# Startup order across the Pool, Activation and Vector queues: first x load, bias preparation, last third of V, and placement of the linear weights

A Trainium2 kernel in raw Bass, reviewed for correctness before it was run.

## The reference

~~~python
import numpy as np
import jax
import jax.numpy as jnp
def _softmax(x, axis=-1):
    return jax.nn.softmax(x, axis=axis)
def _gelu(x):
    return jax.nn.gelu(x, approximate=True)
def _silu(x):
    return jax.nn.silu(x)
def _sigmoid(x):
    return jax.nn.sigmoid(x)
def _layernorm(x, axis=-1, eps=1e-05):
    m = jnp.mean(x, axis=axis, keepdims=True)
    v = jnp.var(x, axis=axis, keepdims=True)
    return (x - m) / jnp.sqrt(v + eps)
def _scatter_add(tgt, idx, src, axis=0):
    return tgt.at[idx].add(src)
def _segment_sum(src, seg, n):
    return jax.ops.segment_sum(src, seg, n)
kernel_name = 'mk_rec_standalone_d1_rec_r8_546657'
def setup_inputs(seed: int=0):
    np.random.seed(seed)
    _w = jnp.asarray
    def _rec_inputs():
        import jax
        import jax.numpy as jnp
        _rk = jax.random.key(seed)
        r_x = jax.random.randint(jax.random.fold_in(_rk, 1), (512, 6250), 0, 2, jnp.int32)
        return r_x
    r_x = _rec_inputs()
    def _L0_rec_setup():
        import jax, jax.numpy as jnp
        import numpy as np
        B, VOCAB, F = (512, 6250, 64)
        key = jax.random.key(seed)
        k1, k2 = jax.random.split(key, 2)
        x = jax.random.randint(k1, (B, VOCAB), 0, 2, dtype=jnp.int32)
        V = jax.random.normal(k2, (VOCAB, F), dtype=jnp.float32) * 0.05
        bias = jnp.zeros((VOCAB, 1), dtype=jnp.float32)
        g_bias = jnp.zeros((), dtype=jnp.float32)
        return {'x': x, 'V': V, 'bias': bias, 'g_bias': g_bias}
    _L0_rec_all = _L0_rec_setup()
    _L0_rec_in = {k: v for k, v in _L0_rec_all.items() if k in ('V', 'bias', 'g_bias')}
    del _L0_rec_all
    return {'r_x': r_x, 'L0_rec_V': _L0_rec_in['V'], 'L0_rec_bias': _L0_rec_in['bias'], 'L0_rec_g_bias': _L0_rec_in['g_bias']}
def reference(r_x, L0_rec_V, L0_rec_bias, L0_rec_g_bias):
    import jax
    import jax.numpy as jnp
    def _L0_rec_ref(x, V, bias, g_bias):
        import jax, jax.numpy as jnp
        import numpy as np
        B, VOCAB, F = (512, 6250, 64)
        xf = x.astype(V.dtype)
        xv = xf @ V
        sum_sq = jnp.sum(xv * xv, axis=-1)
        sq_sum = xf @ jnp.sum(V * V, axis=-1)
        second_order = 0.5 * (sum_sq - sq_sum)
        linear = g_bias + xf @ bias
        return linear + second_order[:, None]
    y = _L0_rec_ref(r_x, L0_rec_V, L0_rec_bias, L0_rec_g_bias)
    return y
_drawn_inputs = setup_inputs
def setup_inputs(seed=0):
    import zlib
    import numpy as np
    out = dict(_drawn_inputs(seed))
    spreads = {'L0_rec_bias': (0.0, 0.1)}
    factors = {}
    for name, (base, spread) in spreads.items():
        noise = np.random.default_rng([zlib.crc32(name.encode()), seed]).standard_normal(out[name].shape)
        drawn = base * np.exp(spread * noise) if base else spread * noise
        out[name] = jnp.asarray(drawn.astype(out[name].dtype))
    for name, factor in factors.items():
        out[name] = (out[name] * factor).astype(out[name].dtype)
    return out
~~~

## The kernel before

This version passed the check below.

~~~python
import concourse.bass as bass
from concourse import mybir
from contextlib import ExitStack
def factorization_machine(nc, x, V, bias, g_bias, out):
    fp32 = mybir.dt.float32
    bf16 = mybir.dt.bfloat16
    fp8 = mybir.dt.float8e4
    i32 = mybir.dt.int32
    u32 = mybir.dt.uint32
    ALU = mybir.AluOpType
    ACT = mybir.ActivationFunctionType
    AX = mybir.AxisListType
    B, K = x.shape
    F = V.shape[1]
    P = 128
    S = 32
    QUAD = 4
    W = QUAD * S
    NQ = P // S
    T = B // P
    GT = P // S
    G = B // S
    NC = -(-K // P)
    ND = NC // QUAD
    Q = NC * S
    QW = Q // QUAD
    OVER = NQ * Q - K
    START = [i * Q for i in range(NQ - 1)] + [K - Q]
    assert NC == QUAD * ND + 1 and OVER < S and T == QUAD
    E = F + 1
    PARTS = 3
    STRIDE = F + 2
    TOP_BITS = 0xC0C0C0C0
    PAIR = 2
    J = PAIR * QUAD
    W2 = PAIR * W
    NS = ND // PAIR
    HALF = ND // 2
    PIECES = [(t, 0, ND) for t in range(T - 2)] + [(T - 2, 0, HALF), (T - 2, HALF, ND), (T - 1, 0, 6), (T - 1, 6, 10), (T - 1, 10, ND)]
    FIRST_PIECE = list(range(T - 1)) + [T]
    TURNS = []
    for k, (t, d0, d1) in enumerate(PIECES):
        cuts = [0, 1, 3] if (t, d0) == (T - 1, 0) else list(range(d0 // PAIR, d1 // PAIR, 3)) + [d1 // PAIR]
        for s, end in zip(cuts, cuts[1:]):
            TURNS += [(k, t, s, end, [h]) for h in range(PAIR)]
    LAST_TURN = [max(u for u, turn in enumerate(TURNS) if turn[1] == t) for t in range(T)]
    ODD_BEHIND = LAST_TURN[:T - 1] + [LAST_TURN[T - 2] + 4]
    V_LOADS = [(0, 4), (4, 8), (8, 12)]
    CHECKS = [(t, 0, ND, [t]) for t in range(T - 2)] + [(T - 2, 0, HALF, [T - 2]), (T - 2, HALF, ND, [T - 1]), (T - 1, 0, 6, [T]), (T - 1, 10, ND, [T + 2])]
    CHECKED = sum(W * (d1 - d0) + (S if d0 == 0 else 0) for _, d0, d1, _ in CHECKS)
    NP = ND // 2
    NL = len(V_LOADS)
    def chunks(d0, d1):
        return QUAD * d0, QUAD * d1 + (d1 == ND)
    ctx = ExitStack()
    with ctx:
        def sb(name, shape, dt):
            return ctx.enter_context(nc.sbuf_tensor(name, shape, dt))
        def ps(name, shape):
            return ctx.enter_context(nc.psum_tensor(name, shape, fp32))
        def sem(name):
            return ctx.enter_context(nc.semaphore(name))
        x_all = sb("x_all", [P, G * Q], i32)
        x_words = x_all[:, 0:G * QW].bitcast(u32).rearrange("p (t g w) -> p t g w", t=T, g=GT)
        x_turned = x_all[:, G * QW:G * QW + T * ND * P].bitcast(u32).rearrange("p (t d b) -> p t d b", t=T, d=ND)
        x_in = x_all[:, :].rearrange("p (g l) -> p g l", g=G)
        odd_cast = sb("odd_cast", [P, T, GT, S], bf16)
        odd_turned = sb("odd_turned", [P, T, GT, S], bf16)
        v_in = sb("v_in", [P, NC, F], fp32)
        v_rest = sb("v_rest", [P, NC, F], fp32)
        v_sq = sb("v_sq", [P, NC, F], fp32)
        wall = sb("wall", [P, NC, PARTS, STRIDE], bf16)
        bias_in = sb("bias_in", [P, W2], fp32)
        bias_turned = sb("bias_turned", [P, J, S], fp32)
        bias_odd = sb("bias_odd", [P, S], fp32)
        w_sum = sb("w_sum", [P, NC], fp32)
        w_all = sb("w_all", [P, NC], fp32)
        w_rest = sb("w_rest", [P, NC], fp32)
        ones = sb("ones", [P, P], fp32)
        g_in = sb("g_in", [1, PARTS, E], fp32)
        table_in = sb("table_in", [P, 1], fp32)
        xv = sb("xv", [P, T, E], fp32)
        xv_sq = sb("xv_sq", [P, F], fp32)
        y_sb = sb("y_sb", [P, T], fp32)
        seen = sb("seen", [P, GT * S * PAIR], u32)
        seen_any = sb("seen_any", [P, 1], fp32)
        minus_half = sb("minus_half", [P, 1], fp32)
        from_half = sb("from_half", [P, len(CHECKS)], fp32)
        general = sb("general", [1, 1], i32)
        scratch = v_sq[:, :, :].rearrange("p n f -> p (n f)")
        gen_float = scratch[:, 0:B].rearrange("p (g c) -> p g c", g=G)
        gen_turned = scratch[:, B:2 * B]
        gen_weights = scratch[:, 2 * B:2 * B + E]
        gen_sum = scratch[:, 3 * B:3 * B + T * E]
        squares = scratch.bitcast(bf16).rearrange("p (g l) -> p g l", g=GT)
        xv_ps = [ps(f"xv_ps{t}", [P, PARTS, E]) for t in range(T)]
        foreign_ps = ps("foreign_ps", [1, 1])
        gen_ps = ps("gen_ps", [P, T * E])
        g_ps = ps("g_ps", [P, 1])
        x_landed = [sem(f"x_landed{k}") for k in range(len(PIECES))]
        v_landed = [sem(f"v_landed{n}") for n in range(NL)]
        odd_landed = sem("odd_landed")
        bias_landed = sem("bias_landed")
        g_landed = sem("g_landed")
        bias_cleared = sem("bias_cleared")
        overlap_cleared = sem("overlap_cleared")
        bias_cut = sem("bias_cut")
        g_cleared = sem("g_cleared")
        consts_set = sem("consts_set")
        table_loaded = sem("table_loaded")
        bias_turned_ready = sem("bias_turned_ready")
        high_placed = sem("high_placed")
        rest_ready = sem("rest_ready")
        mid_placed = sem("mid_placed")
        low_placed = sem("low_placed")
        v_squared = sem("v_squared")
        v_summed = sem("v_summed")
        w_ready = sem("w_ready")
        w_rest_ready = sem("w_rest_ready")
        w_placed = sem("w_placed")
        odd_cast_ready = sem("odd_cast_ready")
        odd_turned_ready = sem("odd_turned_ready")
        x_turned_ready = sem("x_turned_ready")
        x_seen = sem("x_seen")
        masked = sem("masked")
        multiplied = sem("multiplied")
        xv_ready = sem("xv_ready")
        y_ready = sem("y_ready")
        seen_ready = sem("seen_ready")
        half_squared = sem("half_squared")
        foreign_summed = sem("foreign_summed")
        general_ready = sem("general_ready")
        out_done = sem("out_done")
        gen_x_landed = sem("gen_x_landed")
        gen_float_ready = sem("gen_float_ready")
        gen_turned_ready = sem("gen_turned_ready")
        gen_weights_ready = sem("gen_weights_ready")
        gen_multiplied = sem("gen_multiplied")
        gen_added = sem("gen_added")
        g_spread = sem("g_spread")
        g_added = sem("g_added")
        V_COUNT = 16 * NQ
        def load_v(queue, n, quarters):
            d0, d1 = V_LOADS[n]
            for i in quarters:
                queue.dma_start(
                    v_in[S * i:S * i + S, QUAD * d0:QUAD * d1, :].rearrange("c (s j) f -> c s (j f)", j=J),
                    V[START[i] + S + d0 * W:START[i] + S + d1 * W, :].rearrange("(s c j) f -> c s (j f)", c=S, j=J)
                ).then_inc(v_landed[n], 16)
        def load_odd(queue):
            for i in range(NQ):
                queue.dma_start(v_in[S * i:S * i + S, NC - 1, :], V[START[i]:START[i] + S, :]).then_inc(odd_landed, 16)
        def load_bias(queue):
            queue.dma_start(bias_in[0:1, W2 - S:W2], bias[0:S, :].rearrange("l o -> o l")).then_inc(bias_landed, 16)
            queue.dma_start(bias_in[1:1 + NS, :], bias[S:Q, :].rearrange("(s l) o -> s (l o)", l=W2)
                            ).then_inc(bias_landed, 16)
            for i in range(1, NQ):
                queue.dma_start(bias_in[S * i:S * i + 1 + NS, :],
                                bias[START[i] + S - W2:START[i] + Q, :].rearrange("(s l) o -> s (l o)", l=W2)
                                ).then_inc(bias_landed, 16)
        def load_x(queue, k, quarters=range(NQ)):
            t, d0, d1 = PIECES[k]
            lo, hi = (S + d0 * W if d0 else 0), S + d1 * W
            rows = x.rearrange("(g r m) l -> m r g l", r=S, m=T)[t]
            for i in quarters:
                queue.dma_start(x_words[S * i:S * i + S, t, :, lo // QUAD:hi // QUAD].bitcast(fp8),
                                rows[:, :, START[i] + lo:START[i] + hi]).then_inc(x_landed[k], 16)
        def gen_steps(loop, step):
            with loop(0, NS) as s:
                for j in range(J):
                    step(s * J + j, x_in[:, :, bass.ds(s * W2 + S, W2)].rearrange("p g (c j) -> p j g c", j=J)[:, j],
                         s * J + j)
            step(NC - 1, x_in[:, :, 0:S], NC - 1)
        def halves(words):
            return words.bitcast(bf16).rearrange("p (e h) -> p h e", h=2)[:, 1]
        def v_part(tile, n):
            a, b = chunks(2 * n, 2 * n + 2)
            return tile[:, a:b, :]
        def upper(tile, n):
            a, b = chunks(2 * n, 2 * n + 2)
            return tile[:, a:b, :].bitcast(bf16).rearrange("p n (f h) -> p h n f", h=2)[:, 1]
        def placed(n, part):
            a, b = chunks(2 * n, 2 * n + 2)
            return wall[:, a:b, part, 0:F]
        block = ctx.enter_context(nc.Block())
        @block.sync
        def _(sp):
            for n in range(NL):
                load_v(sp, n, (0, 1))
            load_odd(sp)
            sp.wait_ge(g_cleared, 1)
            sp.dma_start(g_in[:, 0, F:E], g_bias.rearrange("(a b) -> a b", b=1)).then_inc(g_landed, 16)
            y_out = out.rearrange("(p m) o -> p (m o)", m=T)
            sp.wait_ge(y_ready, T)
            sp.dma_start(y_out, y_sb[:, :]).then_inc(out_done, 16)
            sp.wait_ge(general_ready, 1)
            with sp.If(sp.value_load(general[0:1, 0:1], min_val=0, max_val=1) > 0):
                for m in range(T):
                    rows = x.rearrange("(g r m) l -> m r g l", r=S, m=T)[m]
                    for i in range(NQ):
                        sp.dma_start(x_in[S * i:S * i + S, GT * m:GT * m + GT, :],
                                     rows[:, :, START[i]:START[i] + Q]).then_inc(gen_x_landed, 16)
                sp.wait_ge(y_ready, 2 * T)
                sp.dma_start(y_out, y_sb[:, :]).then_inc(out_done, 16)
                sp.wait_ge(out_done, 32)
            sp.wait_ge(out_done, 16)
        @block.gpsimd
        def _(pool):
            def place_low(n):
                pool.wait_ge(rest_ready, n + 1)
                nc.gpsimd.tensor_tensor(placed(n, 2), v_part(v_rest, n), upper(v_rest, n), ALU.subtract
                                        ).then_inc(low_placed, 1)
            def cast_odd(t):
                pool.wait_ge(x_landed[FIRST_PIECE[t]], 16 * NQ)
                nc.gpsimd.tensor_copy(odd_cast[:, t, :, :], x_words[:, t, :, 0:S // QUAD].bitcast(fp8)).then_inc(odd_cast_ready, 1)
            pool.wait_ge(bias_cleared, 1)
            load_bias(pool)
            load_x(pool, 0)
            place_low(0)
            place_low(1)
            load_x(pool, 1)
            place_low(2)
            place_low(3)
            load_x(pool, 2)
            place_low(4)
            place_low(5)
            cast_odd(0)
            load_x(pool, 3)
            cast_odd(1)
            load_x(pool, 4)
            load_x(pool, 5)
            load_x(pool, 6)
            cast_odd(2)
            cast_odd(3)
        @block.scalar
        def _(act):
            for n in range(NL):
                load_v(act, n, (2, 3))
            act.wait_ge(consts_set, 2)
            nc.scalar.activation(table_in[:, :], ones[:, 0:1], ACT.Square).then_inc(table_loaded, 1)
            def square_and_place_high(n):
                act.wait_ge(v_landed[n // 2], V_COUNT)
                if n == NP - 1:
                    act.wait_ge(overlap_cleared, 1)
                nc.scalar.activation(v_part(v_sq, n), v_part(v_in, n), ACT.Square).then_inc(v_squared, 1)
                nc.scalar.copy(placed(n, 0), upper(v_in, n)).then_inc(high_placed, 1)
            def place_mid(n):
                act.wait_ge(rest_ready, n + 1)
                nc.scalar.copy(placed(n, 1), upper(v_rest, n)).then_inc(mid_placed, 1)
            def place_w(n):
                a, b = chunks(*V_LOADS[n])
                act.wait_ge(w_ready, n + 1 + (n == NL - 1))
                nc.scalar.copy(wall[:, a:b, 0, F], halves(w_all[:, a:b])).then_inc(w_placed, 1)
                act.wait_ge(w_rest_ready, n + 1)
                nc.scalar.copy(wall[:, a:b, 1, F], halves(w_rest[:, a:b])).then_inc(w_placed, 1)
            def check(n):
                t, d0, d1, pieces = CHECKS[n]
                lo, hi = (S + d0 * W if d0 else 0), S + d1 * W
                for k in pieces:
                    act.wait_ge(x_landed[k], 16 * NQ)
                if n:
                    act.wait_ge(half_squared, n)
                nc.scalar.activation(squares[:, :, lo:hi], x_words[:, t, :, lo // QUAD:hi // QUAD].bitcast(fp8), ACT.Square,
                                     bias=minus_half[:, 0:1], accum_out=from_half[:, n:n + 1]).then_inc(half_squared, 1)
            for n in range(NL):
                square_and_place_high(2 * n)
                square_and_place_high(2 * n + 1)
                place_mid(2 * n)
                place_mid(2 * n + 1)
                if n == 1:
                    place_w(0)
                if n:
                    place_w(n)
            act.wait_ge(v_summed, NP)
            for n in range(len(CHECKS)):
                check(n)
            act.wait_ge(general_ready, 1)
            with act.If(act.value_load(general[0:1, 0:1], min_val=0, max_val=1) > 0):
                def step(n, entries, chunk):
                    act.wait_ge(gen_turned_ready, n + 1)
                    nc.scalar.copy(gen_float, entries).then_inc(gen_float_ready, 1)
                act.wait_ge(gen_x_landed, 16 * NQ * T)
                gen_steps(act.Fori, step)
        @block.vector
        def _(dve):
            nc.vector.memset(bias_in[:, :], 0.0).then_inc(bias_cleared, 1)
            nc.vector.memset(ones[:, :], 1.0).then_inc(consts_set, 1)
            nc.vector.memset(minus_half[:, :], -0.5).then_inc(consts_set, 1)
            nc.vector.memset(g_in[:, :, :], 0.0).then_inc(g_cleared, 1)
            def keep_rest(n):
                dve.wait_ge(v_landed[n // 2], V_COUNT)
                if n == NP - 1:
                    dve.wait_ge(overlap_cleared, 1)
                nc.vector.tensor_tensor(v_part(v_rest, n), v_part(v_in, n), upper(v_in, n), ALU.subtract
                                        ).then_inc(rest_ready, 1)
            def sum_squares(n):
                a, b = chunks(2 * n, 2 * n + 2)
                dve.wait_ge(v_squared, n + 1)
                nc.vector.tensor_reduce(w_sum[:, a:b], v_sq[:, a:b, :], AX.X, ALU.add).then_inc(v_summed, 1)
            def weigh(n):
                d0, d1 = V_LOADS[n]
                a, b = chunks(d0, d1)
                if n == 0:
                    dve.wait_ge(bias_turned_ready, 2)
                quads = slice(QUAD * d0, QUAD * d1)
                dve.wait_ge(v_summed, 2 * n + 2)
                if n == NL - 1:
                    nc.vector.scalar_tensor_tensor(w_all[:, NC - 1:NC], w_sum[:, NC - 1:NC], -0.5, bias_odd[:, 0:1],
                                                   ALU.mult, ALU.add).then_inc(w_ready, 1)
                nc.vector.scalar_tensor_tensor(w_all[:, quads].rearrange("p (s j) -> p s j", j=J),
                                               w_sum[:, quads].rearrange("p (s j) -> p s j", j=J), -0.5,
                                               bias_turned[:, :, 1 + d0 // PAIR:1 + d1 // PAIR].rearrange("p j s -> p s j"),
                                               ALU.mult, ALU.add).then_inc(w_ready, 1)
                dve.wait_ge(w_ready, n + 1 + (n == NL - 1))
                nc.vector.tensor_tensor(w_rest[:, a:b], w_all[:, a:b], halves(w_all[:, a:b]), ALU.subtract
                                        ).then_inc(w_rest_ready, 1)
                dve.wait_ge(w_rest_ready, n + 1)
                nc.vector.tensor_tensor(wall[:, a:b, 2, F], w_rest[:, a:b], halves(w_rest[:, a:b]), ALU.subtract
                                        ).then_inc(w_placed, 1)
            def part_words(t, s0, s1):
                return x_words[:, t, :, (S + s0 * W2) // QUAD:(S + s1 * W2) // QUAD]
            def turn(u):
                k, t, s0, s1, words = TURNS[u]
                dve.wait_ge(x_landed[k], 16 * NQ)
                turned = x_turned[:, t, PAIR * s0:PAIR * s1, :].rearrange("p (s d) (g r) -> p d s g r", d=PAIR, r=S)
                entries = part_words(t, s0, s1).rearrange("p g (s c d) -> p d s g c", c=S, d=PAIR)
                nc.vector.transpose(turned[:, words[0]], entries[:, words[0]]).then_inc(x_turned_ready, 1)
            def turn_odd(t):
                dve.wait_ge(odd_cast_ready, t + 1)
                nc.vector.transpose(odd_turned[:, t, :, :], odd_cast[:, t, :, :]).then_inc(odd_turned_ready, 1)
            def combine(t):
                dve.wait_ge(multiplied, t + 1)
                nc.vector.tensor_reduce(xv[:, t, :], xv_ps[t][:, :, :].rearrange("p k e -> p e k"), AX.X, ALU.add
                                        ).then_inc(xv_ready, 1)
                dve.wait_ge(xv_ready, t + 1)
                if t:
                    dve.wait_ge(y_ready, t)
                nc.vector.tensor_tensor_reduce(xv_sq[:, :], xv[:, t, 0:F], xv[:, t, 0:F], 0.5, xv[:, t, F:E],
                                               ALU.mult, ALU.add, y_sb[:, t:t + 1]).then_inc(y_ready, 1)
            last_quarter = S * (NQ - 1)
            keep_rest(0)
            keep_rest(1)
            sum_squares(0)
            sum_squares(1)
            keep_rest(2)
            keep_rest(3)
            sum_squares(2)
            sum_squares(3)
            dve.wait_ge(bias_landed, 16 * (NQ + 1))
            nc.vector.memset(bias_in[last_quarter:last_quarter + 1, W2 - S:W2 - S + OVER], 0.0
                             ).then_inc(bias_cut, 1)
            dve.wait_ge(bias_cut, 1)
            nc.vector.transpose(bias_odd[:, :], bias_in[:, W2 - S:W2]).then_inc(bias_turned_ready, 1)
            nc.vector.transpose(bias_turned[:, :, :], bias_in[:, :].rearrange("p (c j) -> p j c", j=J)
                                ).then_inc(bias_turned_ready, 1)
            weigh(0)
            weigh(1)
            dve.wait_ge(odd_landed, 16 * NQ)
            nc.vector.memset(v_in[last_quarter:last_quarter + OVER, NC - 1, :], 0.0).then_inc(overlap_cleared, 1)
            keep_rest(4)
            keep_rest(5)
            sum_squares(4)
            sum_squares(5)
            weigh(2)
            for t in range(T - 1):
                first = 4 * t
                turn(first)
                turn(first + 1)
                turn(first + 2)
                turn(first + 3)
                turn_odd(t)
                if t:
                    combine(t - 1)
            first = 4 * (T - 1)
            for u in range(first, first + 4):
                turn(u)
            turn_odd(T - 1)
            combine(T - 2)
            turn(first + 4)
            turn(first + 5)
            groups = seen[:, :].rearrange("p (g c) -> p g c", g=GT)
            nc.vector.tensor_tensor(groups, part_words(T - 1, 3, 4), part_words(T - 1, 4, 5), ALU.bitwise_or).then_inc(x_seen, 1)
            turn(first + 6)
            turn(first + 7)
            dve.wait_ge(x_seen, 1)
            nc.vector.tensor_scalar(seen[:, :], seen[:, :], TOP_BITS, None, ALU.bitwise_and).then_inc(masked, 1)
            dve.wait_ge(masked, 1)
            nc.vector.tensor_reduce(seen_any[:, :], seen[:, :], AX.X, ALU.max).then_inc(seen_ready, 1)
            combine(T - 1)
            dve.wait_ge(foreign_summed, 1)
            nc.vector.tensor_scalar(general[0:1, 0:1], foreign_ps[0:1, 0:1], 0.25 * P * GT * CHECKED, None, ALU.not_equal
                                    ).then_inc(general_ready, 1)
            dve.wait_ge(general_ready, 1)
            with dve.If(dve.value_load(general[0:1, 0:1], min_val=0, max_val=1) > 0):
                dve.sem_inc(gen_turned_ready, 1)
                nc.vector.memset(gen_sum, 0.0).then_inc(gen_added, 1)
                dve.wait_ge(gen_added, 1)
                def step(n, entries, chunk):
                    dve.wait_ge(gen_float_ready, n + 1)
                    nc.vector.transpose(gen_turned.rearrange("p (g r) -> p g r", g=G),
                                        gen_float).then_inc(gen_turned_ready, 1)
                    nc.vector.tensor_copy(gen_weights[:, 0:F], v_in[:, bass.ds(chunk, 1), :].rearrange("p n f -> p (n f)")
                                          ).then_inc(gen_weights_ready, 1)
                    nc.vector.tensor_copy(gen_weights[:, F:E], w_all[:, bass.ds(chunk, 1)]).then_inc(gen_weights_ready, 1)
                    dve.wait_ge(gen_multiplied, n + 1)
                    nc.vector.tensor_tensor(gen_sum, gen_sum, gen_ps[:, :], ALU.add).then_inc(gen_added, 1)
                    dve.wait_ge(gen_added, n + 2)
                gen_steps(dve.Fori, step)
                dve.wait_ge(g_spread, 1)
                dve.wait_ge(out_done, 16)
                sums = gen_sum.rearrange("p (t e) -> p t e", t=T)
                nc.vector.tensor_scalar(sums[:, :, F], sums[:, :, F], g_ps[:, 0:1], None, ALU.add).then_inc(g_added, 1)
                dve.wait_ge(g_added, 1)
                for t in range(T):
                    dve.wait_ge(y_ready, T + t)
                    nc.vector.tensor_tensor_reduce(xv_sq[:, :], sums[:, t, 0:F], sums[:, t, 0:F], 0.5, sums[:, t, F:E],
                                                   ALU.mult, ALU.add, y_sb[:, t:t + 1]).then_inc(y_ready, 1)
        @block.tensor
        def _(pe):
            pe.wait_ge(consts_set, 2)
            pe.wait_ge(g_landed, 16)
            nc.tensor.matmul(g_ps[:, 0:1], ones[0:1, :], g_in[0:1, 0, F:E], start=True, stop=True).then_inc(g_spread, 1)
            for t in range(T):
                nc.tensor.matmul(xv_ps[t][:, :, :], ones[0:1, :], g_in[0:1, :, :], start=True, stop=False)
            for u, (k, t, s0, s1, words) in enumerate(TURNS):
                if t == 0:
                    pe.wait_ge(high_placed, s1)
                    pe.wait_ge(mid_placed, s1)
                    pe.wait_ge(low_placed, s1)
                    pe.wait_ge(w_placed, PARTS * -(-s1 // 2))
                pe.wait_ge(x_turned_ready, u + 1)
                for d in [PAIR * s + word for s in range(s0, s1) for word in words]:
                    rows = x_turned[:, t, d, :].bitcast(fp8).rearrange("p (b q) -> p q b", q=QUAD)
                    for q in range(QUAD):
                        last = nc.tensor.matmul(xv_ps[t][:, :, :], rows[:, q, :], wall[:, QUAD * d + q, :, 0:E],
                                                start=False, stop=(u == LAST_TURN[T - 1] and d == ND - 1 and q == QUAD - 1))
                if u == ODD_BEHIND[t]:
                    pe.wait_ge(odd_turned_ready, t + 1)
                    last = nc.tensor.matmul(xv_ps[t][:, :, :], odd_turned[:, t, :, :].rearrange("p g r -> p (g r)"),
                                     wall[:, NC - 1, :, 0:E], start=False, stop=(t < T - 1))
                if u == LAST_TURN[t]:
                    last.then_inc(multiplied, 1)
            pe.wait_ge(seen_ready, 1)
            nc.tensor.matmul(foreign_ps[0:1, 0:1], seen_any[:, :], ones[:, 0:1], start=True, stop=False)
            for n in range(len(CHECKS)):
                pe.wait_ge(half_squared, n + 1)
                last = nc.tensor.matmul(foreign_ps[0:1, 0:1], from_half[:, n:n + 1], ones[:, 0:1], start=False,
                                        stop=(n == len(CHECKS) - 1))
            last.then_inc(foreign_summed, 1)
            pe.wait_ge(general_ready, 1)
            with pe.If(pe.value_load(general[0:1, 0:1], min_val=0, max_val=1) > 0):
                def step(n, entries, chunk):
                    pe.wait_ge(gen_turned_ready, n + 2)
                    pe.wait_ge(gen_weights_ready, n * 2 + 2)
                    pe.wait_ge(gen_added, n + 1)
                    for t in range(T):
                        last = nc.tensor.matmul(gen_ps[:, t * E:t * E + E], gen_turned[:, t * P:t * P + P], gen_weights,
                                                start=True, stop=True)
                    last.then_inc(gen_multiplied, 1)
                with pe.Fori(0, NC) as n:
                    step(n, None, None)
_INS = ['r_x', 'L0_rec_V', 'L0_rec_bias', 'L0_rec_g_bias']
_OUTS = [((512, 1), 'float32')]
def kernel(**inputs):
    import numpy as _np
    import concourse.bacc as _bacc
    from concourse import mybir as _mybir
    from concourse.bass_utils import run_bass_kernel_spmd as _run
    nc = _bacc.Bacc("TRN2", target_bir_lowering=False, num_devices=1)
    arrays, args = {}, []
    for name in _INS:
        a = _np.ascontiguousarray(inputs[name])
        arrays[f"in_{name}_dram"] = a
        args.append(nc.dram_tensor(f"in_{name}_dram", a.shape, _mybir.dt.from_np(a.dtype), kind="ExternalInput").ap())
    for i, (shape, dtype) in enumerate(_OUTS):
        dt = _mybir.dt.from_np(_np.dtype(dtype))
        args.append(nc.dram_tensor(f"out_{i}_dram", shape, dt, kind="ExternalOutput").ap())
    factorization_machine(nc, *args)
    r = _run(nc, [arrays], core_ids=[0])
    got = tuple(r.results[0][f"out_{i}_dram"] for i in range(len(_OUTS)))
    return got[0]
~~~

## The change

The change reorders startup so that the large x transfer begins at once and no engine stalls on the small bias load. Pool issues the first x piece before it waits for the cleared bias tile. Vector finishes the residuals and row sums of all of V before it touches the bias, and then weighs the three parts back to back. Scalar squares and places all of V first and copies the linear-weight column into `wall` at the end, when the weights are ready.

~~~diff
--- before.py
+++ after.py
@@ -212,11 +212,11 @@
                                         ).then_inc(low_placed, 1)
             def cast_odd(t):
                 pool.wait_ge(x_landed[FIRST_PIECE[t]], 16 * NQ)
                 nc.gpsimd.tensor_copy(odd_cast[:, t, :, :], x_words[:, t, :, 0:S // QUAD].bitcast(fp8)).then_inc(odd_cast_ready, 1)
+            load_x(pool, 0)
             pool.wait_ge(bias_cleared, 1)
             load_bias(pool)
-            load_x(pool, 0)
             place_low(0)
             place_low(1)
             load_x(pool, 1)
             place_low(2)
@@ -266,12 +266,10 @@
                 square_and_place_high(2 * n)
                 square_and_place_high(2 * n + 1)
                 place_mid(2 * n)
                 place_mid(2 * n + 1)
-                if n == 1:
-                    place_w(0)
-                if n:
-                    place_w(n)
+            for n in range(NL):
+                place_w(n)
             act.wait_ge(v_summed, NP)
             for n in range(len(CHECKS)):
                 check(n)
             act.wait_ge(general_ready, 1)
@@ -345,8 +343,14 @@
             keep_rest(2)
             keep_rest(3)
             sum_squares(2)
             sum_squares(3)
+            dve.wait_ge(odd_landed, 16 * NQ)
+            nc.vector.memset(v_in[last_quarter:last_quarter + OVER, NC - 1, :], 0.0).then_inc(overlap_cleared, 1)
+            keep_rest(4)
+            keep_rest(5)
+            sum_squares(4)
+            sum_squares(5)
             dve.wait_ge(bias_landed, 16 * (NQ + 1))
             nc.vector.memset(bias_in[last_quarter:last_quarter + 1, W2 - S:W2 - S + OVER], 0.0
                              ).then_inc(bias_cut, 1)
             dve.wait_ge(bias_cut, 1)
@@ -354,14 +358,8 @@
             nc.vector.transpose(bias_turned[:, :, :], bias_in[:, :].rearrange("p (c j) -> p j c", j=J)
                                 ).then_inc(bias_turned_ready, 1)
             weigh(0)
             weigh(1)
-            dve.wait_ge(odd_landed, 16 * NQ)
-            nc.vector.memset(v_in[last_quarter:last_quarter + OVER, NC - 1, :], 0.0).then_inc(overlap_cleared, 1)
-            keep_rest(4)
-            keep_rest(5)
-            sum_squares(4)
-            sum_squares(5)
             weigh(2)
             for t in range(T - 1):
                 first = 4 * t
                 turn(first)
~~~

## The check

The check is the build for the chip, then a run in the instruction-level simulator with its race detector on. The run must end, and the outputs must be finite and agree with the reference within bounds. The ways it can end:

A. it passes
B. a data race: two accesses to the same memory (SBUF, PSUM or DRAM) that nothing orders, a PSUM bank conflict among them
C. a semaphore race: a wait that different increments can meet, or an increment or clear that is not ordered with a wait and can change what the wait sees
D. deadlock or hang: instructions wait on each other for ever, whether the build finds the cycle, the simulator stops, or the run times out
E. NaN or inf turns up in an output or on the way
F. wrong values: finite, but they differ from the reference by more than the check allows
G. a read of memory that was never written or still holds another tile's data, or an access out of bounds
H. the build refuses the kernel: no space, an operand or instruction that the hardware rules do not allow, or a check of the builder such as low-precision accumulation
I. the chip stops the program with an error

## The review, before the run

**Pool.** `load_x(pool, 0)` writes only `x_words` and signals `x_landed[0]`, and nothing used it earlier. `load_bias` still follows `pool.wait_ge(bias_cleared, 1)`, so the memset of `bias_in` stays ordered before the DMAs. Safe.

**Overlap clearing.** The memset of `v_in[..., NC - 1, :]` still follows `odd_landed` at 64. `keep_rest(5)` and `square_and_place_high(5)` both wait for `overlap_cleared`. `keep_rest(4)` touches chunks 32 to 39 only. Safe.

**Deadlock.** Scalar's main loop now waits only on `v_landed`, `overlap_cleared` and `rest_ready`. Vector's `sum_squares(5)` needs `v_squared` at 6, which Scalar reaches without any weight. The bias part needs `bias_landed` at 80, which depends only on Pool's early instructions. `place_w(2)` needs `w_ready` at 4, and Vector gives exactly four. There is no cycle.

**Scratch reuse.** `squares` aliases `v_sq`. `check` still comes after `act.wait_ge(v_summed, NP)`. Safe.

**Bias tiles.** `bias_cut` and `bias_turned_ready` keep their waits. `weigh(n)` reads `w_sum` after `v_summed` reaches 2n+2. Shapes, dtypes and arithmetic are unchanged, so the numerics do not move.

**`w_placed`.** This place deserves the least trust. Two engines increment it: Scalar twice in each `place_w(n)`, and Vector once at the end of each `weigh(n)`, nine in all. PE waits with `pe.wait_ge(w_placed, PARTS * -(-s1 // 2))`.

With K = 6250, NC is 49, ND is 12 and NS is 6. The turns of t = 0 have cuts 0, 3, 6, so the thresholds are 6 for u = 0 and 1, and 9 for u = 2 and 3. Nine is the full total and is exact. Six is meant to be `weigh(0)`, `weigh(1)`, `place_w(0)` and `place_w(1)`, that is, two from Vector and four from Scalar.

In the old order that set was forced. `weigh(2)` waits for `v_summed` at 6, hence `v_squared` at 6. Scalar issued `square_and_place_high(5)` after `place_w(0)` and `place_w(1)`. Vector's third increment could therefore only be the seventh or later.

In the new order all six squares precede every `place_w`. `weigh(0)`, `weigh(1)` and `weigh(2)` run back to back and wait for nothing that Scalar's weight copies produce. Six can now be reached as 2 + 4 or as 3 + 3. In the second case the last copy of `place_w(1)`, `wall[:, 16:32, 1, F]`, is not yet counted.

PE's next wait, `x_turned_ready` at u + 1, does not help. The turns follow `weigh(2)` on Vector, so it proves Vector's three increments and nothing about Scalar's weight copies. The other waits at s1 = 3 cover only columns 0 to F-1.

Turn 0 multiplies d = 0, 2, 4, and d = 4 reads chunks 16 to 19 over `0:E`, column F included. It reads bytes that Scalar may still be writing.

The margin is thin. Vector needs about ten small operations to reach its third increment. Scalar needs four copies with a fixed cost near 200 ns each, by the Trainium skill's "VectorE: DVE Perf Modes" cycle table. Neither order is guaranteed. Even if this run orders them well and the values are right, a detector that reasons about semaphore counts sees one threshold met by either `weigh(2)` or `place_w(1)`.

**Other semaphores.** `v_landed`, `odd_landed`, `bias_landed` and `x_landed` are waited on at full totals. `high_placed`, `mid_placed`, `low_placed`, `w_ready`, `w_rest_ready` and `x_turned_ready` each have one in-order producer.

The fault is most naturally reported on the wait itself. The second possibility is a report on the unordered write and read of `wall`.

A 0.12, B 0.21, C 0.60, D 0.02, E 0.01, F 0.02, G 0.01, H 0.005, I 0.005.

Forecast: C

## The result

The version failed with a semaphore race.

~~~text
SemaphoreRace: DVE (I-391) increments semaphore 128:w_placed from 7 to 8 and is not ordered after PE (I-677)'s wait for it >= 6, which can be met by Activation (I-198) (incremented it to 1), Activation (I-200) (incremented it to 3), Activation (I-202) (incremented it to 4), Activation (I-204) (incremented it to 6) and also by Activation (I-198) (incremented it to 1), Activation (I-200) (incremented it to 3), Activation (I-202) (incremented it to 4) and this update: on hardware the wait may pass after either.
~~~

## The repair

A later version passed the same check. Against the failing version:

~~~diff
--- before.py
+++ after.py
@@ -118,6 +118,7 @@
         w_ready = sem("w_ready")
         w_rest_ready = sem("w_rest_ready")
         w_placed = sem("w_placed")
+        w_low_placed = sem("w_low_placed")
         odd_cast_ready = sem("odd_cast_ready")
         odd_turned_ready = sem("odd_turned_ready")
         x_turned_ready = sem("x_turned_ready")
@@ -314,7 +315,7 @@
                                         ).then_inc(w_rest_ready, 1)
                 dve.wait_ge(w_rest_ready, n + 1)
                 nc.vector.tensor_tensor(wall[:, a:b, 2, F], w_rest[:, a:b], halves(w_rest[:, a:b]), ALU.subtract
-                                        ).then_inc(w_placed, 1)
+                                        ).then_inc(w_low_placed, 1)
             def part_words(t, s0, s1):
                 return x_words[:, t, :, (S + s0 * W2) // QUAD:(S + s1 * W2) // QUAD]
             def turn(u):
@@ -425,7 +426,8 @@
                     pe.wait_ge(high_placed, s1)
                     pe.wait_ge(mid_placed, s1)
                     pe.wait_ge(low_placed, s1)
-                    pe.wait_ge(w_placed, PARTS * -(-s1 // 2))
+                    pe.wait_ge(w_placed, (PARTS - 1) * -(-s1 // 2))
+                    pe.wait_ge(w_low_placed, -(-s1 // 2))
                 pe.wait_ge(x_turned_ready, u + 1)
                 for d in [PAIR * s + word for s in range(s0, s1) for word in words]:
                     rows = x_turned[:, t, d, :].bitcast(fp8).rearrange("p (b q) -> p q b", q=QUAD)
~~~

## Which parts matter

Each of these was run through the same check:

- only the part of the repair at lines 121 to 121 (from `odd_cast_ready = sem("odd_cast_ready")`) of the failing version: failed with a semaphore race, as before
- the repair without its part at lines 317 to 317 (from `).then_inc(w_placed, 1)`) of the failing version: deadlocked ("DeadlockException: Deadlock detected! / simulate(): machine quiescent with 14 timeline(s) still parked — deadlock: /   core 0 I-1015: parked on DeviceAcquire { device: Engine { engine: DVE, component: WAIT_STAGE }, role: OTHER, parts: DeviceParts { mask: 65535, mode: 0 } }")
- the repair without its part at lines 428 to 428 (from `pe.wait_ge(w_placed, PARTS * -(-s1 // 2))`) of the failing version: deadlocked ("DeadlockException: Deadlock detected! / simulate(): machine quiescent with 14 timeline(s) still parked — deadlock: /   core 0 I-1011: parked on DeviceAcquire { device: Engine { engine: DVE, component: WAIT_STAGE }, role: OTHER, parts: DeviceParts { mask: 65535, mode: 0 } }")

## Why

**The shared count.** `w_placed` has two producers. Each `place_w(n)` on Scalar adds two, and each `weigh(n)` on Vector adds one through its last `.then_inc(w_placed, 1)`. PE waits with `pe.wait_ge(w_placed, PARTS * -(-s1 // 2))`. The four turns of t = 0 have s1 = 3, 3, 6, 6, so the thresholds are 6, 6, 9, 9. Nine is the whole total and has one meaning. Six is meant to be `weigh(0)`, `weigh(1)`, `place_w(0)` and `place_w(1)`, which is 2 + 4.

**Why six was safe before.** In the old code Scalar ran `place_w(0)` and `place_w(1)` before `square_and_place_high(4)`. Vector's `sum_squares(4)` waits for `v_squared` at 5, and `weigh(2)` follows it. Vector's third increment therefore came after Scalar's first four.

**What the change removed.** Scalar now issues all six squares before any `place_w`. Every remaining wait in `weigh(2)` (`v_summed`, `w_ready`, `w_rest_ready`) is on a semaphore that Vector itself increments. Nothing orders Vector's third increment after Scalar's fourth, so six can also be 3 + 3.

**Reading the message.** Activation is named for the increments to 1, 3, 4 and 6. Vector is the only other producer, so the increments to 2 and 5 are Vector's. I-391, from 7 to 8, is then Vector's third: the one in `weigh(2)`. I-204, Scalar's fourth, is the second copy of `place_w(1)`. In the message's second set I-391 stands in place of I-204, so PE could pass before `wall[:, 16:32, 1, F]` is written. The first turn multiplies d = 0, 2, 4, and d = 4 reads chunks 16 to 19 with column F included. In this run the intended order did occur. The detector objects because the other was possible. I-677 is one of the two waits at six; the text does not say which.

**The repair.** Vector's increment moves to `w_low_placed`, and PE waits for each producer separately. `w_placed` now counts Scalar only, with thresholds 4, 4, 6, 6. `w_low_placed` counts Vector only, with thresholds 2, 2, 3, 3. Each count has one in-order producer, so each threshold names definite copies. This cures the missing order and does not merely silence the check: PE now really waits for Scalar's fourth copy.

**The parts.** The declaration alone failed with the same race, since it changes no count. The other two parts need each other.

- Without the line 317 part, Vector's increments in `weigh` still go to `w_placed`. PE's wait for `w_low_placed` at 2, in its first turn, has no producer and never passes.
- Without the line 428 part, Scalar's six increments are all that reach `w_placed`. PE passes its waits at 6 and parks at 9 on the third turn.

In both cases Vector's `combine(0)` comes after its turns for t = 1 and waits for `multiplied`. PE gives that only after its last turn of t = 0. This agrees with the parked DVE in the reports, although they do not print which wait it was.

**What is unrelated or unsettled.** Moving `load_x(pool, 0)` ahead of the bias has no part in the fault. Neither the Scalar hunk nor the two Vector hunks were run alone. By the code, the Scalar hunk alone already removes the order (not run). The two Vector hunks alone would deadlock (not run). In code order, the old Scalar has `place_w(0)` ahead of `square_and_place_high(4)`, and the new Vector has `sum_squares(4)` ahead of `weigh(0)`. `place_w(0)` would wait for `weigh(0)`, and `sum_squares(4)` for that square.

## On a chip

It could do harm: the message says that on hardware the wait may pass after either set, and by the code PE could then multiply unwritten entries of `wall[:, 16:32, 1, F]` and spoil the linear term, and nothing in the kernel checks for that. The window is narrowed, because PE also waits for a turn that follows `weigh(2)`, and no run above shows wrong values. This rests on the tool message and the code.

## The review in hindsight

The forecast was right, in letter and in place. The deciding step was to list who increments `w_placed` and ask which sets of increments can add up to six: "Six can now be reached as 2 + 4 or as 3 + 3." The message's two sets are the same, with Vector's first two increments left unprinted.

It also found what had held the old count together: `weigh(2)` depended on a square that Scalar issued only after its first four weight copies. That dependency was nowhere stated as a wait on `w_placed`, and the change to Scalar's order removed it.

It tested the wait that might have rescued the code, `x_turned_ready`, and saw that it "proves Vector's three increments and nothing about Scalar's weight copies". It named the copy left uncounted, `wall[:, 16:32, 1, F]`, and that is what the message's second set lacks. It also allowed that the run might happen to order the increments well, which it did.

The choice of C over B rested on the wait itself being ambiguous, and that is the form the tool reported.

## What to carry to other kernels

When instructions are reordered on an engine, look at every semaphore that two engines increment and that is waited on below its full total. List each combination of increments that can reach the threshold, and find the line that excludes all but one; that line may be an unrelated wait which, after the reorder, no longer gives that order. Here, giving each of the two in-order producers its own semaphore and waiting on both made every threshold exact, but the increment and the waits must move together: in the runs above, moving only one of them deadlocked.
